# A change to a kernel

A Trainium2 kernel in raw Bass. Each change is traced through the code before it is run; then its result is given, and at the end why.

## The inputs

From the reference program:

~~~python
kernel_name = 'mk_adaln_d1_jaxref_r4_48d38d'
~~~

The reference program's inputs, by name, type and shape:

~~~text
L0_attn_x: float32 [4, 1024, 256]
L0_attn_w_qkv: float32 [768, 256]
L0_attn_b_qkv: float32 [768]
L0_attn_w_o: float32 [256, 256]
L0_attn_b_o: float32 [256]
L0_ffn_gate_weight: float32 [32, 256]
L0_ffn_e_score_correction_bias: float32 [32]
L0_ffn_experts_gate_up: float32 [32, 256, 256]
L0_ffn_experts_down: float32 [32, 256, 128]
L0_ffn_shared_gate_w: float32 [256, 256]
L0_ffn_shared_up_w: float32 [256, 256]
L0_ffn_shared_down_w: float32 [256, 256]
L0_c: float32 [4, 256]
L0_wmod: float32 [256, 1536]
~~~

## The kernel

This version passes the check below. Parts that the changes do not touch are left out, as marked.

~~~python
from contextlib import ExitStack
import concourse.bass as bass
from concourse import mybir
from concourse.alu_op_type import AluOpType as ALU
ACT = mybir.ActivationFunctionType
F32 = mybir.dt.float32
BF16 = mybir.dt.bfloat16
I32 = mybir.dt.int32
AX = mybir.AxisListType
P = 128
B, S, D = 4, 1024, 256
H, HD = 16, 16
T = B * S
KC = D // P
CH = 512
TPC = CH // P
CPB = S // CH
LN_EPS = 1e-5
HG = 4
NG = H // HG
KT = S // P
HALF = P // 2
TERMS = 3
QROWS = TERMS * HD
# ... lines 25 to 27 left out
E, TOPK = 32, 6
GROUPS, TOPG = 8, 4
EPG = E // GROUPS
INTER = 128
SHARED = 256
# ... lines 33 to 39 left out
ROW = D + 2 * E
RES_ROWS = T * TOPK + 2 * E * P
QH = S // 512
# ... lines 43 to 45 left out
LAST = B * CPB - 1
# ... lines 47 to 63 left out
def wait(eng, sem, value):
    if not isinstance(value, int) or value > 0:
        eng.wait_ge(sem, value)
class Chain:
    def __init__(self, eng, sem, base=0):
        self.eng, self.sem, self.count, self.links = eng, sem, base, 0
# ... lines 70 to 96 left out
def load_group(sp, env, b, g, first=0, end=LOADS):
    n = 0
    for r in range(TERMS):
        for q_or_k, (rows, parts) in enumerate((((env.qa, env.qb), Q_PART), ((env.ka, env.kb), K_PART))):
            for x in range(2):
                for to, part in zip(rows, parts):
                    at = HALF * x + HD * r
                    of = ((g % 2) * HG + x * (HG // 2)) * HD
# ... lines 105 to 112 left out
def projection_phase(nc, env):
# ... lines 114 to 118 left out
    with ExitStack() as ctx:
        def sb(name, shape, dt):
            return ctx.enter_context(nc.sbuf_tensor(name, shape, dt))
# ... lines 122 to 143 left out
        psT = ctx.enter_context(nc.psum_tensor("psT", [P, KC, CH], F32))
        psQK = ctx.enter_context(nc.psum_tensor("psQK", [P, QKT, CH], F32))
        psV = ctx.enter_context(nc.psum_tensor("psV", [P, 2, 2, D], F32))
# ... lines 147 to 340 left out
        def _(pe):
            def turn(c, u):
                pe.wait_ge(normed, c + 1)
                wait(pe, modulated, KC * c)
                for k in range(KC):
                    for i in range(TPC):
                        mm = nc.tensor.transpose(psT[:, k, i * P:(i + 1) * P], xhat[:, u, i, k * P:(k + 1) * P],
                                                 env.ident[:])
                    mm.then_inc(turned, 1)
            def queries_keys(c, u):
                pe.wait_ge(modulated, KC * (c + 1))
                for j in range(QKT):
# ... lines 353 to 355 left out
                    for k in range(KC):
                        mm = nc.tensor.matmul(psQK[:, j], env.wqkv[:, j // KC, k, (j % KC) * P:(j % KC) * P + P],
# ... lines 358 to 377 left out
            def values(c, u):
                if isinstance(c, int) and c == 0:
                    pe.wait_ge(rows_ok, 1)
                for n in range(2):
                    wait(pe, v_ok, 2 * (c - 1) + n + 1)
                    for i in range(2):
                        for k in range(KC):
                            mm = nc.tensor.matmul(psV[:, n, i], hT[:, u, k, (2 * n + i) * P:(2 * n + i + 1) * P],
# ... lines 386 to 400 left out
def project_half(pe, env, c, half, to):
# ... lines 402 to 405 left out
    for i in range(TPC // 2):
        at = (half * TPC // 2 + i) * P
        for m in range(KC):
            mm = env.nc.tensor.matmul(out[:, i], env.vals[:, m, at:at + P], env.wo_g[:, m], start=(m == 0),
                                      stop=(m == KC - 1))
    mm.then_inc(env.projected, 1)
def turn_half(pe, env, c, k, to):
    if k == 0:
        pe.wait_ge(env.h2_ok, c + 1)
    for i in range(TPC):
        mm = env.nc.tensor.transpose(to[:, i * P:(i + 1) * P], env.rows_of(c)[:, i, k * P:(k + 1) * P], env.ident[:])
    mm.then_inc(env.turned, 1)
def gate(pe, env, c, to):
    pe.wait_ge(env.h2T_ok, KC * (c + 1))
    for i in range(TPC):
        for k in range(KC):
            mm = env.nc.tensor.matmul(to[:, i * E:(i + 1) * E], env.h2T_of(c)[:, k, i * P:(i + 1) * P], env.gate_w[:, k],
                                      start=(k == 0), stop=(k == KC - 1))
    mm.then_inc(env.gated, 1)
def place(pe, env, c, to):
    pe.wait_ge(env.sel_ok, c + 1)
    t_ = env.nc.tensor
# ... lines 428 to 432 left out
    for i in range(TPC):
        mm = t_.matmul(to[:, TPC * E:(TPC + 1) * E], env.ones[:], env.sel[:, i], start=(i == 0), stop=(i == TPC - 1))
    mm.then_inc(env.placed, 1)
def turned_out(act, env, c, k, of):
    act.wait_ge(env.turned, KC * c + k + 1)
    if k == 0:
        wait(act, env.h2T_out, 16 * min(c, LAST - 1))
    env.nc.scalar.activation(env.h2T_of(c)[:, k], of, ACT.Copy).then_inc(env.h2T_ok, 1)
def half_scores(act, env, c, of):
    act.wait_ge(env.gated, c + 1)
    wait(act, env.sc_ok, c)
    env.nc.scalar.activation(env.bent[:], of[:, 0:TPC * E], ACT.Tanh, scale=0.5).then_inc(env.bent_ok, 1)
def route_part(dve, env, chain, c, d, of):
# ... lines 446 to 448 left out
    def bc(ap, *shape):
        return ap.to_broadcast([P, *shape])
# ... lines 451 to 462 left out
    if d == VALUES:
        dve.wait_ge(env.vals_in, 16 * VALS_LOADS * (c + 1))
        v.tensor_tensor(env.vals[:], env.vals[:], env.inv[:], ALU.mult).then_inc(env.vals_ok, 1)
    elif d in (44, 48):
        half = (d - 44) // 4
        dve.wait_ge(env.projected, 2 * c + half + 1)
        dve.wait_ge(env.biased, c + 1)
        pair = slice(half * TPC // 2, (half + 1) * TPC // 2)
        v.tensor_tensor(env.x2[:, TPC * c + 2 * half:TPC * c + 2 * half + 2], of.rearrange("p (i d) -> p i d", i=2),
                        env.xin[:, pair], ALU.add).then_inc(env.x2_ok, 1)
    elif d == 46:
        dve.wait_ge(env.x2_ok, 2 * c + 1)
# ... lines 475 to 477 left out
    elif d == 50:
        dve.wait_ge(env.x2_ok, 2 * c + 2)
# ... lines 480 to 504 left out
    elif 57 <= d < 57 + 3 * ROUNDS:
        n, part = divmod(d - 57, 3)
# ... lines 507 to 594 left out
def scale_out(dve, env, b):
    v = env.nc.vector
    wait(dve, env.projected, 2 * CPB * b)
    wait(dve, env.biased, CPB * b)
    ga = env.modb[:, b, 0]
    v.tensor_tensor(env.wo_g[:], env.wo[:], ga.unsqueeze(1).to_broadcast([P, KC, D]), ALU.mult).then_inc(env.wo_ok, 1)
    v.tensor_tensor(env.bo_g[:], env.bo_bc[:], ga, ALU.mult).then_inc(env.bo_ok, 1)
def attention_phase(nc, env, block):
    PIECES = HG * (S // P) * 2
    PAIRS = HG // 2
    NGR = B * NG
    ALL = STEPS * NGR
    with ExitStack() as ctx:
        def sb(name, shape, dt):
            return ctx.enter_context(nc.sbuf_tensor(name, shape, dt))
        qa, qb, ka, kb, va = env.qa, env.qb, env.ka, env.kb, env.va
        probs = env.wide[:, GPART * NG:].rearrange("p (n h q) -> p n h q", n=2, h=HG)
# ... lines 612 to 618 stand in the diff
        neg_max_t = sb("neg_max_t", [P, HG * KT], BF16)
        psE = ctx.enter_context(nc.psum_tensor("psE", [P, 2, 2, 512], F32))
        psM = ctx.enter_context(nc.psum_tensor("psM", [P, RING, 512], F32))
        psO = ctx.enter_context(nc.psum_tensor("psO", [P, 512], F32))
        (scored, exp_ok, summed, piece_done, piece_read, max_ready, max_stored, max_there, o_read,
         o_stored, den_in, divided, inv_stored, ch) = (
            env.sem("att_" + n) for n in ("scored", "exp_ok", "summed", "piece_done", "piece_read",
                                          "max_ready", "max_stored", "max_there", "o_read", "o_stored", "den_in", "divided", "inv_stored", "chain"))
        env.inv_stored = inv_stored
        env.exp_ok, env.summed, env.piece_read, env.o_read, env.o_stored = exp_ok, summed, piece_read, o_read, o_stored
        loaded = env.loaded
        pads_built, spare_in, const_in = (env.sem("att_" + n) for n in ("pads_built", "spare_in", "const_in"))
        env.max_stored = max_stored
        env.spare_in = spare_in
# ... lines 633 to 645 left out
        def _(sp):
# ... lines 647 to 657 left out
            def store(group):
                b, g = divmod(group, NG)
                sp.wait_ge(o_read, QH * (group + 1))
                for j in range(HG):
                    at = 2 * HD * j
                    sp.dma_start(env.den_d[b, g, j], o_sb[at + HD:at + HD + 1]).then_inc(o_stored, 16)
                for j in range(HG):
                    at = 2 * HD * j
                    sp.dma_start(env.o_d[b, g * HG + j].rearrange("r d a -> d r a"), o_sb[at:at + HD]
                                 ).then_inc(o_stored, 16)
            def load_sums(group):
                sp.wait_ge(o_stored, 16 * 2 * HG * (group + 1))
                sp.dma_start(den[:], env.den_d[group // NG, group % NG].rearrange("j r a -> (j r) a")).then_inc(den_in, 16)
            def store_inverse(group):
                b, g = divmod(group, NG)
                sp.wait_ge(divided, group + 1)
                sp.dma_start(env.inv_d[b, g * HG:(g + 1) * HG].rearrange("j r d a -> (j r) d a"),
                             inverse[:].unsqueeze(1).to_broadcast([HG * HD, HD, S // HD])).then_inc(inv_stored, 16)
# ... lines 676 to 692 stand in the diff
            for g in range(1, NG):
                load_group(sp, env, 0, g)
            put_max(0)
            for to, of in ((env.wo, env.woT), (env.gate_w, env.gateT), (env.wsg, env.wsgT), (env.wsd, env.wsdT)):
                sp.dma_start(to[:], of.rearrange("(k p) n -> p k n", p=P)).then_inc(const_in, 16)
# ... lines 698 to 701 left out
            spare = env.lists[E * CAP:LIST_ROWS].rearrange("(k p) n -> p k n", p=P)
            for k in range(E):
# ... lines 704 to 714 stand in the diff
                    finish_values(group - 1)
                    b, g = divmod(group - 1, NG)
                    sp.wait_ge(summed, STEPS * group)
                    if b < B - 1:
# ... lines 719 to 721 left out
                if group % 2 and 0 <= c < LAST - 1:
                    store_turned(c)
                if group + 1 < NGR:
# ... lines 725 to 730 stand in the diff
            g = nc.gpsimd
            chain = Chain(pool, env.pool_chain)
            floats = {"allow_small_or_imprecise_dtypes": True}
            g.memset(env.pad_row[:, 0:TARGET], 0.0).then_inc(pads_built, 1)
            g.iota(env.pad_row[:, TARGET:ROW].bitcast(I32), [[P, E]], base=T * TOPK, channel_multiplier=1
                   ).then_inc(pads_built, 1)
            g.iota(spare_to[:], [[P, E], [0, E]], base=T * TOPK + E * P, channel_multiplier=1).then_inc(pads_built, 1)
# ... lines 738 to 754 left out
            def normalise(c):
# ... lines 756 to 765 left out
                g.tensor_tensor(env.rows[:, :, 0:D], env.xhat[:],
                                env.modb[:, b, 1].unsqueeze(1).to_broadcast([P, TPC, D]), ALU.add).then_inc(env.h2_ok, 1)
# ... lines 768 to 774 left out
        def _(dve):
# ... lines 776 to 790 left out
            def divide(group):
                dve.wait_ge(den_in, 16 * (group + 1))
                wait(dve, inv_stored, 16 * group)
# ... lines 794 to 822 left out
        def _(act):
            def copy_out(group, qh):
                act.wait_ge(summed, STEPS * group + KT * (qh + 1))
                if qh == 0:
                    wait(act, o_stored, 16 * 2 * HG * group)
                nc.scalar.activation(o_sb[:, :, qh * 32:(qh + 1) * 32], psO[:].rearrange("p (a r) -> p r a", r=HD),
                                     ACT.Copy).then_inc(o_read, 1)
# ... lines 830 to 850 left out
        def _(pe):
            def piece(group, n):
# ... lines 853 to 856 left out
                rows = slice(HALF * x, HALF * x + QROWS)
# ... lines 858 to 860 left out
            def scores(step, g, s, pair):
                wait(pe, exp_ok, 2 * (step - 1) + pair + 1)
                qh, kt = s // KT, s % KT
                for q, k, rows in ((qa, ka, QROWS + 1), (qb, kb, QROWS)):
                    for x in (0, 1) if pair == 0 else (1, 0):
                        part = slice(HALF * x, HALF * x + rows)
                        mm = nc.tensor.matmul(psE[:, pair, x], k[g][part, pair, kt * P:(kt + 1) * P],
                                              q[g][part, pair, qh * 512:(qh + 1) * 512], start=(q is qa),
                                              stop=(q is qb))
                mm.then_inc(scored, 1)
            def weighted_values(step):
# ... lines 872 to 874 left out
                if kt == 0:
                    wait(pe, o_read, QH * group + qh)
                for h in range(HG):
                    x, pair = divmod(h, PAIRS)
                    mm = nc.tensor.matmul(psO[32 * h:32 * h + 32], va[g][:, kt, 32 * h:32 * h + 32],
                                          probs[:, s % 2, 2 * pair + x], start=(kt == 0), stop=(kt == KT - 1))
                mm.then_inc(summed, 1)
            def route_products(step):
# ... lines 883 to 885 left out
                to = psM[:, slot_of(step)]
# ... lines 887 to 896 left out
            def slot_free(step):
# ... lines 898 to 900 left out
                if w in (PROJECT, PROJECT + 1):
                    pe.wait_ge(env.x2_ok, 2 * c + w - PROJECT + 1)
# ... lines 903 to 914 left out
            for step in range(ALL):
# ... lines 916 to 919 left out
                to, first = pieces_for(step)
                if to < NGR and first == 0:
                    pe.wait_ge(loaded[to % NG], 16 * LOADS * (to // NG + 1))
# ... lines 923 to 938 left out
def scatter_chunk(nc, env, c):
    for i in range(TPC):
        for j in range(TOPK):
            nc.gpsimd.indirect_dma_start(
                env.lists[:, :], bass.IndirectOffsetOnAxis(ap=env.slot6[:, i, j:j + 1], axis=0),
# ... lines 944 to 949 stand in the diff
        def sb(name, shape, dt=F32):
            return ctx.enter_context(nc.sbuf_tensor(name, shape, dt))
        def ps(name, shape, dt=F32):
            return ctx.enter_context(nc.psum_tensor(name, shape, dt))
        past = sb("past", [P, 2, WORD, E])
        past_n = sb("past_n", [P, 2, E])
        tile_e, tile_w = (sb(n, [P, 2, WORD]) for n in ("tile_e", "tile_w"))
        tile_c, tile_r = (sb(n, [P, 2]) for n in ("tile_c", "tile_r"))
# ... lines 958 to 979 stand in the diff
            load_gate_up(sp, env, GU_PART * (NG - 1), E)
            for e in range(0, E, DOWN_PART):
# ... lines 982 to 984 left out
            with sp.Fori(0, E) as e:
                end = sp.value_load(env.pad_slot[0:1, bass.ds(e, 1)], min_val=0, max_val=LIST_ROWS - P)
                sp.dma_start(env.lists[bass.ds(end, P)], env.pad_row[:]).then_inc(env.pads_out, 16)
            sp.wait_ge(table_ok, 1)
            for n in range(2):
                sp.dma_start(env.table_d[n * P:(n + 1) * P], table[:, n]).then_inc(env.table_out, 16)
        @block.gpsimd
        def _(pool):
            pool.wait_ge(env.routed, LAST + 1)
            scatter_chunk(nc, env, LAST)
        @block.scalar
        def _(act):
            a = nc.scalar
            def fetch(n):
# ... lines 999 to 1025 stand in the diff
            chain = Chain(dve, ch)
            link = chain.link
# ... lines 1028 to 1044 stand in the diff
                x2 = env.x2[:, TPC * c:TPC * (c + 1)]
                v.tensor_tensor(x2, psX[:], x2, ALU.add).then_inc(y_read, 1)
            def part(d, of=None):
                route_part(dve, env, steps, LAST, d, of)
            def normalise():
                dve.wait_ge(env.inverted, LAST + 1)
                for i in range(TPC):
                    ins = v.tensor_scalar(env.xhat[:, i], env.x2[:, TPC * LAST + i], env.mean[:, i:i + 1],
                                          env.rstd[:, i:i + 1], ALU.subtract, ALU.mult)
                link(ins)
# ... lines 1055 to 1076 stand in the diff
            link(v.tensor_copy(need_f[:], need_i[:]))
            link(v.tensor_tensor_scan(need_cum[:], env.ones_e[:], need_f[:], 0.0, ALU.mult, ALU.add))
            link(v.tensor_tensor(past[:], bc(need_cum[:].unsqueeze(1).unsqueeze(1), 2, WORD, E),
                                 bc(env.tile_no[:].unsqueeze(3), 2, WORD, E), ALU.is_le))
            v.tensor_reduce(tile_e[:], past[:], AX.X, ALU.add)
            link(v.tensor_tensor(past_n[:], past[:, :, WORD - 1], bc(need_f[:].unsqueeze(1), 2, E), ALU.mult))
# ... lines 1083 to 1085 left out
            link(v.tensor_scalar(tile_c[:], tile_e[:, :, WORD - 1], float(CAP), None, ALU.mult))
            v.scalar_tensor_tensor(out=table[:, :, 0], in0=tile_r[:], scalar=float(P), in1=tile_c[:], op0=ALU.mult,
                                   op1=ALU.add)
# ... lines 1089 to 1150 stand in the diff
    with ExitStack() as ctx:
        def sb(name, shape, dt=F32):
# ... lines 1153 to 1160 stand in the diff
        pair = sb("ex_pair", [P, DEEP, 2], I32)
        mark = env.lists_mark
        psX, psGU, psA, psY = (ctx.enter_context(nc.psum_tensor(n, [P, 2, 512], F32)) for n in (
            "ex_psX", "ex_psGU", "ex_psA", "ex_psY"))
        (place_in, x_done, x_ok, dest_ok, gu_done, silu_ok, act_ok, a_done, a_ok, y_done, y_ok,
         marked, released) = (env.sem("ex_" + n) for n in (
            "place_in", "x_done", "x_ok", "dest_ok", "gu_done", "silu_ok", "act_ok", "a_done", "a_ok",
            "y_done", "y_ok", "marked", "released"))
        rows_in, scattered = ([env.sem(f"ex_{n}{u}") for u in range(DEEP)] for n in ("rows_in", "scattered"))
        env.landed = scattered
# ... lines 1171 to 1180 left out
        def experts(eng):
            words = {}
            def expert(t, u, back):
                k, n = divmod(u - back + WORD - 1, WORD)
                if isinstance(t, int):
                    key = (t - u) // DEEP, k
                else:
                    key = "round", k
                if key not in words:
                    words[key] = eng.value_load(place[0:1, bass.ds(t - u + WORD * k, 1), 1], min_val=0,
                                                max_val=(1 << EBITS * WORD) - 1)
                return (words[key] >> (EBITS * n)) & (E - 1)
            return expert
# ... lines 1194 to 1201 stand in the diff
                if exists(t):
# ... lines 1203 to 1209 stand in the diff
            expert = experts(pe)
            def body(t, u):
                if u == 0 and exists(t - 1):
                    expert(t, u, 1)
                if exists(t):
# ... lines 1215 to 1221 stand in the diff
                    n = (u + 1) % 2
                    e = expert(t, u, 1)
                    pe.wait_ge(x_ok, t)
                    wait(pe, act_ok, t - 2)
                    for k in range(KC):
                        mm = nc.tensor.matmul(psGU[:, n, 0:2 * INTER], xT[:, n, k * P:(k + 1) * P],
                                              gu_w[:, bass.ds(e, 1), k].rearrange("p o n -> p (o n)"),
                                              start=(k == 0), stop=(k == KC - 1))
                    mm.then_inc(gu_done, 1)
                    if u + 1 < DEEP and exists(t):
                        expert(t + 1, u + 1, 1)
                if exists(t - 2):
                    pe.wait_ge(act_ok, t - 1)
                    wait(pe, a_ok, t - 3)
                    nc.tensor.transpose(psA[:, u % 2, 0:P], act_e[:, u % 2], env.ident[:]).then_inc(a_done, 1)
                if exists(t - 3):
                    n = (u + 1) % 2
                    e = expert(t, u, 3)
                    pe.wait_ge(a_ok, t - 2)
                    wait(pe, y_ok, t - 4)
                    nc.tensor.matmul(psY[:, n, 0:D], actT[:, n], down_w[:, bass.ds(e, 1)].rearrange("p o n -> p (o n)"),
                                     start=True, stop=True).then_inc(y_done, 1)
            def wait_rows(eng, t, u):
                eng.wait_ge(rows_in[u], 16 * (t // DEEP + 1) if isinstance(t, int) else (t - u) * (16 // DEEP) + 16)
# ... lines 1246 to 1251 stand in the diff
            def body(t, u):
                if exists(t):
                    act.wait_ge(x_done, t + 1)
                    wait(act, gu_done, t - 1)
                    nc.scalar.activation(xT[:, u % 2], psX[:, u % 2, 0:D], ACT.Copy).then_inc(x_ok, 1)
                if exists(t - 1):
                    n = (u + 1) % 2
                    act.wait_ge(gu_done, t)
                    wait(act, act_ok, t - 2)
                    nc.scalar.activation(silu[:, n], psGU[:, n, 0:INTER], ACT.Silu).then_inc(silu_ok, 1)
            over_steps(act, body)
        @block.vector
        def _(dve):
            expert = experts(dve)
            def body(t, u):
                if exists(t - 2):
                    dve.wait_ge(a_done, t - 1)
                    wait(dve, y_done, t - 4)
                    nc.vector.tensor_copy(actT[:, u % 2], psA[:, u % 2, 0:P]).then_inc(a_ok, 1)
                if exists(t - 1):
                    n = (u + 1) % 2
                    dve.wait_ge(silu_ok, t)
                    wait(dve, a_done, t - 3 + 1)
                    nc.vector.tensor_tensor(act_e[:, n], psGU[:, n, INTER:2 * INTER], silu[:, n],
                                            ALU.mult).then_inc(act_ok, 1)
                if exists(t):
# ... lines 1278 to 1284 stand in the diff
                    dve.wait_ge(y_done, t - 2)
                    n = (u - 3) % DEEP
# ... lines 1287 to 1289 left out
            def wait_round(eng, sem, t, u):
                wait(eng, sem, 16 * (t // DEEP) if isinstance(t, int) else (t - u) * (16 // DEEP))
            dve.wait_ge(place_in, 16)
            over_steps(dve, body)
        @block.gpsimd
        def _(pool):
# ... lines 1296 to 1303 left out
            for u in range(CPB):
                pool.wait_ge(env.scattered[u], 16 * B * TPC * TOPK)
# ... lines 1306 to 1308 left out
def combine_phase(nc, env, block):
# ... lines 1310 to 1312 left out
    with ExitStack() as ctx:
        def sb(name, shape, dt=F32):
            return ctx.enter_context(nc.sbuf_tensor(name, shape, dt))
# ... lines 1316 to 1318 left out
        added, ch = (env.sem("co_" + n) for n in ("added", "chain"))
        six_in, stored = ([env.sem(f"co_{n}{u}") for u in range(BUFS)] for n in ("six_in", "stored"))
# ... lines 1321 to 1354 left out
def declare(nc, env, ctx):
    def sb(name, shape, dt):
        return ctx.enter_context(nc.sbuf_tensor(name, shape, dt))
    def dram(name, shape, dt):
        return nc.dram_tensor(name, shape, dt).ap()
    env.sem = lambda name: ctx.enter_context(nc.semaphore(name))
    env.wide = sb("wide", [P, E * KC * 2 * INTER + E * D], F32)
    env.qa, env.qb, env.ka, env.kb = ([env.wide[:, GPART * g + QPART * n:GPART * g + QPART * (n + 1)].bitcast(BF16)
                                       .rearrange("p (h t) -> p h t", h=HG // 2) for g in range(NG)] for n in range(4))
    env.va = [env.wide[:, GPART * g + 4 * QPART:GPART * (g + 1)].rearrange("p (k n) -> p k n", k=KT) for g in range(NG)]
    env.loaded = [env.sem(f"loaded{g}") for g in range(NG)]
    env.key_ones = env.sem("key_ones")
    env.ident = sb("ident", [P, P], F32)
    env.modc = sb("modc", [P, 2, KC, B], F32)
    env.modb = sb("modb", [P, B, 4, D], F32)
    env.mod_d = dram("modulation", (B, 4 * D), F32)
    env.qk_parts = dram("qk_parts", (2, 3, B, KC, P, S), BF16)
    env.v_d = dram("v_values", (B, NG, P, KT, HG * 2 * HD), F32)
    env.max_d = dram("maxima", (HG * KT, P // 32, 32), BF16)
    env.o_d = dram("o_sums", (B, H, HD, HD, S // HD), F32)
    env.inv_d = dram("inverse_sums", (B, H, HD, HD, S // HD), F32)
    env.den_d = dram("sums", (B, NG, HG, HD, S // HD), F32)
    env.h2T_d = dram("turned", (LAST - 1, P, KC, CH), F32)
    env.lists = dram("lists", (LIST_ROWS, ROW), F32)
    env.table_d = dram("tile_table", (2 * P, 2), I32)
    env.results = dram("results", (RES_ROWS, D), F32)
def declare_projection(nc, env, ctx):
    env.wqkv = ctx.enter_context(nc.sbuf_tensor("wqkv", [P, 3, KC, D], F32))
    env.bqk = ctx.enter_context(nc.sbuf_tensor("bqk", [P, 2, KC], F32))
    env.bv_bc = ctx.enter_context(nc.sbuf_tensor("bv_bc", [P, D], F32))
def declare_routing(nc, env, ctx):
    def sb(name, shape, dt=F32):
        return ctx.enter_context(nc.sbuf_tensor(name, shape, dt))
    for_sb = {"wo": [P, KC, D], "wsd": [P, KC, D], "bo_bc": [P, D], "gate_w": [P, KC, E], "ebias": [P, E],
              "wsg": [P, KC, 2 * SHARED], "pad_row": [P, ROW]}
    env.wo, env.wsd, env.bo_bc, env.gate_w, env.ebias, env.wsg, env.pad_row = (
        sb(name, shape) for name, shape in for_sb.items())
    env.nc = nc
# ... lines 1393 to 1407 stand in the diff
    env.mean, env.diff, env.var, env.minus_half, env.rstd, env.newton, env.wsum, env.wrec, env.tok6 = (
        sb(n, [P, TPC]) for n in ("mean2", "diff2", "var2", "minus_half", "rstd2", "newton2", "wsum", "wrec", "tok6"))
    env.guess = sb("guess", [P, TPC], I32)
    env.sc, env.sfc, env.slot, env.chosen, env.rank = (
        sb(n, [P, TPC, E]) for n in ("sc", "sfc", "slot", "chosen", "rank"))
    env.bent = sb("bent", [P, TPC * E])
    env.masked, env.unmasked = (sb(n, [P, TPC, E + KEYS - TOPK]) for n in ("masked", "unmasked"))
    env.gmax, env.gleft = (sb(n, [P, TPC, GROUPS + KEYS - TOPG]) for n in ("gmax", "gleft"))
    env.gmask, env.top, env.gkeys, env.keys = (sb(n, [P, TPC, KEYS]) for n in ("gmask", "top", "gkeys", "keys"))
    env.sel = sb("sel", [P, TPC, E], BF16)
    env.following = sb("following", [P, 2, E])
    env.list_at, env.ones_e = (sb(n, [P, E]) for n in ("list_at", "ones_e"))
    env.pad_at = sb("pad_at", [P, 1])
    env.before, env.ones = (sb(n, [P, P], BF16) for n in ("before", "ones"))
    env.tile_no = sb("tile_no", [P, 2, WORD])
    env.shift_w = sb("shift_w", [P, WORD])
    env.scattered = [env.sem(f"scattered{u}") for u in range(CPB)]
    (env.vals_in, env.vals_ok, env.wo_ok, env.bo_ok, env.x_in, env.biased, env.projected, env.x2_ok, env.stats_ok,
     env.inverted, env.h2_ok, env.turned, env.h2T_ok, env.h2T_out, env.gated, env.bent_ok, env.sc_ok, env.sel_ok,
     env.placed, env.placed_read, env.routed, env.consts, env.zeroed, env.pool_chain, env.dve_chain, env.gu_in,
     env.down_in, env.pads_known, env.pads_out, env.table_out) = (env.sem("rt_" + n) for n in (
        "vals_in", "vals_ok", "wo_ok", "bo_ok", "x_in", "biased", "projected", "x2_ok", "stats_ok", "inverted",
        "h2_ok", "turned", "h2T_ok", "h2T_out", "gated", "bent_ok", "sc_ok", "sel_ok", "placed", "placed_read",
        "routed", "consts", "zeroed", "pool_chain", "dve_chain", "gu_in", "down_in", "pads_known", "pads_out",
        "table_out"))
# ... lines 1433 to 1440 stand in the diff
        declare_projection(nc, env, projection_ctx)
        projection_phase(nc, env)
# ... lines 1443 to 1480 left out
    env = Env()
    env.x, env.cT, env.wmod, env.wqkvT = aps["x"], aps["cT"], aps["wmod"], aps["wqkvT"]
    env.bqk_d, env.bv_d, env.woT, env.bo_d = aps["bqk_d"], aps["bv_d"], aps["woT"], aps["bo_d"]
    env.gateT, env.ebias_d, env.wsgT, env.wsdT = aps["gateT"], aps["ebias_d"], aps["wsgT"], aps["wsdT"]
    env.guT, env.downT = aps["guT"], aps["downT"]
    env.out = nc.dram_tensor("out_0_dram", (T, D), F32, kind="ExternalOutput").ap()
# ... lines 1487 to 1490 left out
~~~

## The check

Each version is built for the chip and then run in the instruction-level simulator with its race detector on. The run must end, and the outputs must be finite and agree with the reference within bounds. A version can fail by a data race, a semaphore race, a deadlock, NaN or inf, wrong values, a read of memory that it has not written, or a refusal by the build. The simulator fills memory that was never written with NaN and refuses most reads of bytes that still belong to an earlier tile. The race detector takes semaphore waits and drains, with what follows from them, as order. Queue order serves between TensorE's matmuls and transposes, except in the row-tile case below; on another engine it does not order a compute instruction's write after an earlier compute instruction's read, whatever the distance. It also counts as data races, when nothing orders them, two engines on one PSUM bank and 32-partition quadrant, reads included; two matmuls from different row tiles of one tiling mode into one bank and quadrant; and two Pool instructions in which different Q7 cores both read or both write the same 16 partitions, the cores being counted from each operand's start partition. A wait on an engine's compute instruction covers its earlier compute instructions. Most reads of SBUF or PSUM bytes last written under another tensor's name are refused, padding included.

## Change 1, to the kernel above

~~~diff
--- before.py
+++ after.py
@@ -612,7 +612,7 @@
         o_sb = sb("o_sb", [P, HD, S // HD], F32)
         den = sb("den", [HG * HD, S // HD], F32)
         inverse = sb("inverse", [HG * HD, S // HD], F32)
-        spare_to = sb("spare_to", [P, E, E], I32)
+        spare_to = env.h2Ts[:, 0].rearrange("p k t -> p (k t)").bitcast(I32).rearrange("p (e f) -> p e f", e=E)
         piece_max = sb("piece_max", [P, HG * KT, 2], F32)
         row_max = sb("row_max", [P, HG * KT], F32)
         neg_max = sb("neg_max", [P, HG * KT], BF16)
@@ -676,17 +676,13 @@
             def load_x(c):
                 wait(sp, env.x2_ok, 2 * c)
                 sp.dma_start(env.xin[:], x_d[c]).then_inc(env.x_in, 16)
-            def load_values(c):
+            def load_values(c, to, of):
                 b, u = divmod(c, CPB)
-                sp.wait_ge(inv_stored, 16 * 2 * (c + 1))
-                wait(sp, env.projected, 2 * c)
-                wait(sp, env.h2_ok, c)
                 for m in range(KC):
-                    for to, of in ((env.vals, env.o_d), (env.inv, env.inv_d)):
-                        sp.dma_start(
-                            to[:, m].rearrange("p (h a) -> p h a", h=H // CPB),
-                            of[b, u * H // CPB:(u + 1) * H // CPB].rearrange("h (m r) d a -> m (r d) h a", m=KC)[m]
-                            ).then_inc(env.vals_in, 16)
+                    sp.dma_start(
+                        to[:, m].rearrange("p (h a) -> p h a", h=H // CPB),
+                        of[b, u * H // CPB:(u + 1) * H // CPB].rearrange("h (m r) d a -> m (r d) h a", m=KC)[m]
+                        ).then_inc(env.vals_in, 16)
             def store_turned(c):
                 sp.wait_ge(env.h2T_ok, KC * (c + 1))
                 sp.dma_start(env.h2T_d[c], env.h2T[:]).then_inc(env.h2T_out, 16)
@@ -704,11 +700,17 @@
                 sp.dma_start(spare[:, k, 0:TARGET], env.pad_row[:, 0:TARGET]).then_inc(spare_in, 16)
             sp.dma_start(spare[:, :, TARGET:ROW], spare_to[:].bitcast(F32)).then_inc(spare_in, 16)
             def finish_values(group):
+                c = group // 2
                 store(group)
                 load_sums(group)
+                if group % 2:
+                    wait(sp, env.projected, 2 * c)
+                    wait(sp, env.h2_ok, c)
+                    load_values(c, env.vals, env.o_d)
                 store_inverse(group)
                 if group % 2:
-                    load_values(group // 2)
+                    sp.wait_ge(inv_stored, 16 * 2 * (c + 1))
+                    load_values(c, env.inv, env.inv_d)
             for group in range(NGR):
                 c = group // 2 - 1
                 if group:
@@ -725,6 +727,10 @@
                     put_max(group + 1)
                 if group % 2 == 0 and c >= 0:
                     load_x(c + 1)
+            sp.wait_ge(spare_in, 16 * (E + 1))
+            for n in range(2):
+                sp.wait_ge(env.h2T_out, 16 * (n + 1))
+                sp.dma_start(env.h2Ts[:, n], env.h2T_d[n]).then_inc(env.h2T_in[n], 16)
             finish_values(NGR - 1)
         @block.gpsimd
         def _(pool):
@@ -944,6 +950,7 @@
                 env.rows_of(c)[:, i, :], None).then_inc(env.scattered[c % CPB], 16)
 def closing_phase(nc, env, block):
     SC = SHARED // P
+    BANKS = 3
     ORDER = (LAST - 1, *range(LAST - 1), LAST)
     STEPS_ALL = STEPS * B * NG
     with ExitStack() as ctx:
@@ -958,22 +965,25 @@
         table = sb("table", [P, 2, 2], I32)
         total, need_f, need_cum = (sb(n, [P, E]) for n in ("total", "need_f", "need_cum"))
         need_i = sb("need_i", [P, E], I32)
-        act_s = sb("act_s", [P, SC, CH])
+        act_s = [sb("act_s", [P, SC, CH]), env.h2T]
         h2Ts = env.h2Ts
-        psGU = ps("psGU", [P, 3, CH])
+        psGU = ps("psGU", [P, BANKS, CH])
         psX = ps("psX", [P, TPC, D])
         psT = ps("psT2", [P, KC, CH])
         psGP = ps("psGP", [P, (TPC + 1) * E])
-        BANK = {("g", 0): 0, ("u", 0): 1, ("g", 1): 2, ("u", 1): 0}
         (gu_done, silu_ok, a_ok, y_done, y_read, wsd_ok, table_ok, ch) = (env.sem("rt_" + n) for n in (
             "gu_done", "silu_ok", "a_ok", "y_done", "y_read", "wsd_ok", "table_ok", "chain"))
-        h2T_in = [env.sem(f"rt_h2T_in{u}") for u in range(2)]
+        h2T_in = env.h2T_in
         env.y_read, env.table_ok = y_read, table_ok
         def turned_of(n):
             c = ORDER[n]
             return env.h2T_of(c) if c >= LAST - 1 else h2Ts[:, (n - 1) % 2]
         def batch_number(n):
             return sum(ORDER[i] // CPB != ORDER[i - 1] // CPB for i in range(1, n + 1))
+        def first_of_batch(k):
+            return [n for n in range(len(ORDER)) if batch_number(n) == k][0]
+        def bank(n, m, side):
+            return (2 * (SC * n + m) + side) % BANKS
         @block.sync
         def _(sp):
             sp.wait_ge(env.spare_in, 16 * (E + 1))
@@ -999,27 +1009,29 @@
                 if n > 2:
                     act.wait_ge(gu_done, 2 * SC * (n - 1))
                 act.dma_start(h2Ts[:, (n - 1) % 2], env.h2T_d[ORDER[n]]).then_inc(h2T_in[(n - 1) % 2], 16)
-            def gate_shared(n):
+            def gate_shared(n, m):
+                act.wait_ge(gu_done, 2 * (SC * n + m) + 1)
+                if m == 0:
+                    wait(act, y_done, n - 1)
+                a.activation(act_s[n % 2][:, m], psGU[:, bank(n, m, 0)], ACT.Silu).then_inc(silu_ok, 1)
+            for n in range(2):
                 for m in range(SC):
-                    act.wait_ge(gu_done, 2 * (SC * n + m) + 1)
-                    if m == 0:
-                        wait(act, y_done, n)
-                    a.activation(act_s[:, m], psGU[:, BANK["g", m]], ACT.Silu).then_inc(silu_ok, 1)
+                    gate_shared(n, m)
             act.wait_ge(env.h2T_out, 16 * (LAST - 1))
-            act.wait_ge(env.spare_in, 16 * (E + 1))
-            act.wait_ge(env.inv_stored, 16 * B * NG)
-            fetch(1)
-            fetch(2)
-            gate_shared(0)
-            gate_shared(1)
             fetch(3)
+            gate_shared(2, 0)
+            gate_shared(2, 1)
+            fetch(4)
+            gate_shared(3, 0)
             for k in range(KC):
                 turned_out(act, env, LAST, k, psT[:, k])
             half_scores(act, env, LAST, psGP[:])
-            for n in range(2, len(ORDER)):
-                gate_shared(n)
-                if n + 2 < len(ORDER) - 1:
-                    fetch(n + 2)
+            gate_shared(3, 1)
+            for n in range(4, len(ORDER)):
+                if n + 1 < len(ORDER) - 1:
+                    fetch(n + 1)
+                for m in range(SC):
+                    gate_shared(n, m)
         @block.vector
         def _(dve):
             v = nc.vector
@@ -1028,17 +1040,17 @@
             steps = env.steps
             def bc(ap, *shape):
                 return ap.to_broadcast([P, *shape])
-            def scale_shared(n):
-                wait(dve, y_done, n)
-                v.tensor_tensor(env.wsd_g[:], env.wsd[:], bc(env.modb[:, ORDER[n] // CPB, 3].unsqueeze(1), KC, D),
+            def scale_shared(k):
+                n = first_of_batch(k)
+                if k > 1:
+                    dve.wait_ge(y_done, first_of_batch(k - 1))
+                v.tensor_tensor(env.wsd_g[k % 2][:], env.wsd[:], bc(env.modb[:, ORDER[n] // CPB, 3].unsqueeze(1), KC, D),
                                 ALU.mult).then_inc(wsd_ok, 1)
-            def multiply_shared(n):
-                if n == 0 or ORDER[n] // CPB != ORDER[n - 1] // CPB:
-                    scale_shared(n)
-                for m in range(SC):
-                    dve.wait_ge(silu_ok, SC * n + m + 1)
-                    dve.wait_ge(gu_done, 2 * (SC * n + m) + 2)
-                    v.tensor_tensor(act_s[:, m], psGU[:, BANK["u", m]], act_s[:, m], ALU.mult).then_inc(a_ok, 1)
+            def multiply_shared(n, m):
+                dve.wait_ge(silu_ok, SC * n + m + 1)
+                dve.wait_ge(gu_done, 2 * (SC * n + m) + 2)
+                v.tensor_tensor(act_s[n % 2][:, m], psGU[:, bank(n, m, 1)], act_s[n % 2][:, m], ALU.mult
+                                ).then_inc(a_ok, 1)
             def add_shared(n):
                 c = ORDER[n]
                 dve.wait_ge(y_done, n + 1)
@@ -1055,22 +1067,38 @@
                 link(v.tensor_tensor(env.xhat[:], env.xhat[:], bc(env.modb[:, B - 1, 2].unsqueeze(1), TPC, D), ALU.mult))
                 v.tensor_tensor(env.last_rows[:, :, 0:D], env.xhat[:], bc(env.modb[:, B - 1, 1].unsqueeze(1), TPC, D),
                                 ALU.add).then_inc(env.h2_ok, 1)
-            multiply_shared(0)
+            scale_shared(0)
+            scale_shared(1)
+            for n in range(2):
+                for m in range(SC):
+                    multiply_shared(n, m)
+                add_shared(n)
             part(VALUES)
             for d in range(VALUES + 1, 48):
                 part(d, psX[:, 0:TPC // 2].rearrange("p i d -> p (i d)"))
-            for d in range(48, 100):
+            for d in range(48, 56):
                 part(d, psX[:, TPC // 2:TPC].rearrange("p i d -> p (i d)"))
+            multiply_shared(2, 0)
+            for d in range(56, 100):
+                part(d)
             normalise()
-            add_shared(0)
-            multiply_shared(1)
-            for d in range(100, 116):
-                part(d, psGP[:])
-            add_shared(1)
-            for d in range(116, 121):
+            multiply_shared(2, 1)
+            multiply_shared(3, 0)
+            for d in range(100, 112):
+                part(d)
+            for d in (112, 113, 114, 115, 117):
+                part(d)
+            add_shared(2)
+            for d in (116, 118, 119, 120):
                 part(d, psGP[:])
             dve.wait_ge(env.placed_read, LAST + 1)
             v.tensor_tensor(env.pad_slot[:], env.following[:, 0], bc(env.pad_at[:], E), ALU.add).then_inc(env.pads_known, 1)
+            scale_shared(2)
+            multiply_shared(3, 1)
+            for m in range(SC):
+                multiply_shared(4, m)
+            add_shared(3)
+            add_shared(4)
             link(v.tensor_tensor(total[:], env.following[:, 0], env.list_at[:], ALU.subtract))
             link(v.tensor_scalar(need_i[:], total[:], float(P - 1), None, ALU.add))
             link(v.tensor_scalar(need_i[:], need_i[:], P.bit_length() - 1, None, ALU.arith_shift_right))
@@ -1089,62 +1117,72 @@
             link(v.tensor_tensor(tile_w[:], tile_w[:], bc(env.shift_w[:].unsqueeze(1), 2, WORD), ALU.mult))
             with nc.allow_low_precision(reason="whole numbers below 2 ** 20"):
                 v.tensor_reduce(table[:, :, 1], tile_w[:], AX.X, ALU.add).then_inc(table_ok, 1)
-            for n in range(2, len(ORDER)):
-                multiply_shared(n)
+            for n in range(5, len(ORDER)):
+                if first_of_batch(batch_number(n)) == n:
+                    scale_shared(batch_number(n))
+                for m in range(SC):
+                    multiply_shared(n, m)
                 add_shared(n)
         @block.tensor
         def _(pe):
             t_ = nc.tensor
-            def shared_in(n, m):
+            def shared_in(n, m, side):
                 c = ORDER[n]
-                if m == 0 and c < LAST - 1:
+                if m == 0 and side == 0 and c < LAST - 1:
                     pe.wait_ge(h2T_in[(n - 1) % 2], 16 * ((n + 1) // 2))
-                if m == 0 and c == LAST:
+                if m == 0 and side == 0 and c == LAST:
                     pe.wait_ge(env.h2T_ok, KC * (LAST + 1))
-                for side, what in enumerate(("g", "u")):
-                    if m == 0 or what == "u":
-                        wait(pe, a_ok, SC * n)
-                    if m == 1 and what == "u":
-                        pe.wait_ge(silu_ok, SC * n + 1)
-                    for k in range(KC):
-                        mm = t_.matmul(psGU[:, BANK[what, m]],
-                                       env.wsg[:, k, side * SHARED + m * P:side * SHARED + (m + 1) * P], turned_of(n)[:, k],
-                                       start=(k == 0), stop=(k == KC - 1))
-                    mm.then_inc(gu_done, 1)
+                done, kind = divmod(2 * (SC * n + m) + side - BANKS, 2)
+                if done >= 0:
+                    pe.wait_ge(a_ok if kind else silu_ok, done + 1)
+                for k in range(KC):
+                    mm = t_.matmul(psGU[:, bank(n, m, side)],
+                                   env.wsg[:, k, side * SHARED + m * P:side * SHARED + (m + 1) * P], turned_of(n)[:, k],
+                                   start=(k == 0), stop=(k == KC - 1))
+                mm.then_inc(gu_done, 1)
             def shared_out(n):
                 pe.wait_ge(wsd_ok, batch_number(n) + 1)
                 pe.wait_ge(a_ok, SC * (n + 1))
                 wait(pe, y_read, n)
                 for i in range(TPC):
                     for m in range(SC):
-                        mm = t_.matmul(psX[:, i], act_s[:, m, i * P:(i + 1) * P], env.wsd_g[:, m], start=(m == 0),
-                                       stop=(m == SC - 1))
+                        mm = t_.matmul(psX[:, i], act_s[n % 2][:, m, i * P:(i + 1) * P],
+                                       env.wsd_g[batch_number(n) % 2][:, m], start=(m == 0), stop=(m == SC - 1))
                 mm.then_inc(y_done, 1)
+            def rest_in(n):
+                for m, side in ((0, 1), (1, 0), (1, 1)):
+                    shared_in(n, m, side)
             pe.wait_ge(env.exp_ok, 2 * STEPS_ALL)
+            shared_in(0, 0, 0)
+            rest_in(0)
+            shared_in(1, 0, 0)
             pe.wait_ge(env.piece_read, 2 * HG * KT * B * NG)
             pe.wait_ge(env.placed_read, LAST)
-            shared_in(0, 0)
-            shared_in(0, 1)
-            pe.wait_ge(env.o_read, QH * B * NG)
+            shared_out(0)
+            rest_in(1)
+            shared_in(2, 0, 0)
+            shared_out(1)
+            pe.wait_ge(y_read, 2)
             for half in range(2):
                 project_half(pe, env, LAST, half, psX[:, half * TPC // 2:(half + 1) * TPC // 2].rearrange("p i d -> p (i d)"))
-            pe.wait_ge(env.x2_ok, 2 * (LAST + 1))
-            shared_out(0)
-            shared_in(1, 0)
-            shared_in(1, 1)
+            rest_in(2)
+            shared_in(3, 0, 0)
             for k in range(KC):
                 turn_half(pe, env, LAST, k, psT[:, k])
+            shared_in(3, 0, 1)
+            pe.wait_ge(env.o_read, QH * B * NG)
             gate(pe, env, LAST, psGP[:])
-            shared_out(1)
-            shared_in(2, 0)
+            pe.wait_ge(env.x2_ok, 2 * (LAST + 1))
+            shared_out(2)
+            shared_in(3, 1, 0)
             pe.wait_ge(env.bent_ok, LAST + 1)
             place(pe, env, LAST, psGP[:])
-            shared_in(2, 1)
-            shared_out(2)
-            for n in range(3, len(ORDER)):
-                for m in range(SC):
-                    shared_in(n, m)
-                shared_out(n)
+            shared_in(3, 1, 1)
+            for n in range(4, len(ORDER)):
+                shared_in(n, 0, 0)
+                shared_out(n - 1)
+                rest_in(n)
+            shared_out(LAST)
 def expert_phase(nc, env, block):
     DEEP = 8
     STEPS = TILES + 3
@@ -1153,8 +1191,8 @@
             return ctx.enter_context(nc.sbuf_tensor(name, shape, dt))
         gu_w = env.gu_w
         down_w = env.down_w
-        place = sb("place", [1, 2 * P, 2], I32)
-        rows = sb("ex_rows", [P, DEEP, ROW])
+        place = env.wo_g[0:1].rearrange("o k d -> o (k d)").bitcast(I32).rearrange("o (t n) -> o t n", n=2)
+        rows = [(env.rows if u < TPC else env.last_rows)[:, u % TPC] for u in range(DEEP)]
         xT = sb("ex_xT", [P, 2, D])
         silu, act_e, actT = (sb(n, [P, 2, INTER]) for n in ("ex_silu", "ex_act", "ex_actT"))
         y = env.vals_inv[:].rearrange("p n k t -> p (n k t)").rearrange("p (n d) -> p n d", n=DEEP)
@@ -1194,8 +1232,7 @@
         @block.sync
         def _(sp):
             sp.wait_ge(env.table_out, 16 * 2)
-            sp.wait_ge(env.y_read, LAST + 1)
-            sp.dma_start(place[:], env.table_d.unsqueeze(0)).then_inc(place_in, 16)
+            sp.dma_start(place, env.table_d.unsqueeze(0)).then_inc(place_in, 16)
             sp.wait_ge(place_in, 16)
             sp.wait_ge(marked, 1)
             def body(t, u):
@@ -1203,7 +1240,7 @@
                     row = sp.value_load(place[0:1, bass.ds(t, 1), 0], min_val=0, max_val=LIST_ROWS - P)
                     wait(sp, x_done, t - DEEP + 1)
                     wait(sp, dest_ok, t - DEEP + 1)
-                    sp.dma_start(rows[:, u], env.lists[bass.ds(row, P)]).then_inc(rows_in[u], 16)
+                    sp.dma_start(rows[u], env.lists[bass.ds(row, P)]).then_inc(rows_in[u], 16)
             over_steps(sp, body)
         @block.tensor
         def _(pe):
@@ -1215,7 +1252,7 @@
                     wait_rows(pe, t, u)
                     wait(pe, x_ok, t - 1)
                     for k in range(KC):
-                        mm = nc.tensor.transpose(psX[:, u % 2, k * P:(k + 1) * P], rows[:, u, k * P:(k + 1) * P],
+                        mm = nc.tensor.transpose(psX[:, u % 2, k * P:(k + 1) * P], rows[u][:, k * P:(k + 1) * P],
                                                  env.ident[:])
                     mm.then_inc(x_done, 1)
                 if exists(t - 1):
@@ -1246,6 +1283,7 @@
             pe.wait_ge(place_in, 16)
             pe.wait_ge(env.gu_in, 16 * NG)
             pe.wait_ge(env.down_in, 16 * (E // DOWN_PART))
+            pe.wait_ge(env.y_read, LAST + 1)
             over_steps(pe, body)
         @block.scalar
         def _(act):
@@ -1278,7 +1316,7 @@
                     e = expert(t, u, 0)
                     dve.wait_ge(x_done, t + 1)
                     wait_round(dve, scattered[u], t, u)
-                    both = rows[:, u, D:ROW].rearrange("p (k e) -> p k e", k=2)
+                    both = rows[u][:, D:ROW].rearrange("p (k e) -> p k e", k=2)
                     nc.vector.tensor_copy(pair[:, u].unsqueeze(2), both[:, :, bass.ds(e, 1)].bitcast(I32)
                                           ).then_inc(dest_ok, 1)
                 if exists(t - 3):
@@ -1393,15 +1431,17 @@
     env.x2 = sb("x2", [P, T // P, D])
     env.gu_w = env.wide[:, 0:E * KC * 2 * INTER].rearrange("p (e k n) -> p e k n", e=E, k=KC)
     env.down_w = env.wide[:, E * KC * 2 * INTER:].rearrange("p (e n) -> p e n", e=E)
-    env.rows = sb("rows", [P, TPC, ROW])
+    env.rows, env.last_rows = (sb(n, [P, TPC, ROW]) for n in ("rows", "last_rows"))
     env.slot6 = sb("slot6", [P, TPC, TOPK], I32)
     env.pad_slot = sb("pad_slot", [P, E], I32)
     env.lists_mark = sb("lists_mark", [P, 2])
-    env.wo_g, env.wsd_g = (sb(n, [P, KC, D]) for n in ("wo_g", "wsd_g"))
+    env.wo_g = sb("wo_g", [P, KC, D])
     env.bo_g = sb("bo_g", [P, D])
     env.vals_inv = sb("vals_inv", [P, 2, KC, CH])
     env.vals, env.inv = env.vals_inv[:, 0], env.vals_inv[:, 1]
     env.h2T = sb("h2T", [P, KC, CH])
+    env.h2Ts = sb("h2Ts", [P, 2, KC, CH])
+    env.h2T_in = [env.sem(f"rt_h2T_in{u}") for u in range(2)]
     env.xin = sb("xin2", [P, TPC, D])
     env.xhat = env.vals.rearrange("p k n -> p (k n)").rearrange("p (i d) -> p i d", i=TPC)
     env.stats = sb("stats2", [P, TPC, 6])
@@ -1433,8 +1473,7 @@
     env.h2T_of = lambda c: env.h2T[:] if c < LAST else env.xin[:].rearrange("p i d -> p (i d)").rearrange("p (k t) -> p k t", k=KC)
     env.rows_of = lambda c: env.rows if c < LAST else env.last_rows
 def declare_closing(nc, env, ctx):
-    env.h2Ts = ctx.enter_context(nc.sbuf_tensor("h2Ts", [P, 2, KC, CH], F32))
-    env.last_rows = ctx.enter_context(nc.sbuf_tensor("last_rows", [P, TPC, ROW], F32))
+    env.wsd_g = [ctx.enter_context(nc.sbuf_tensor("wsd_g", [P, KC, D], F32)), env.wo]
 def build(nc, env, ctx):
     declare(nc, env, ctx)
     with ExitStack() as projection_ctx:
~~~

### Trace

1. Hunks in order.
- 612: `spare_to` becomes an I32 view of `env.h2Ts[:, 0]`; the attention phase loses a 4096 B tensor.
- 676, 700: `load_values` is split into `vals` and `inv` loads; the waits on `projected`, `h2_ok` and `inv_stored` move with them.
- 725: SP loads `h2Ts[:, 0..1]` and increments `env.h2T_in`.
- 944, 958: `act_s` becomes a list of a new tensor and `env.h2T`; `BANK` becomes `bank(n, m, side)`.
- 999: the ACT order is new; `act.wait_ge(env.spare_in...)`, `act.wait_ge(env.inv_stored...)`, `fetch(1)` and `fetch(2)` go.
- 1028 to 1076: `scale_shared` goes by batch, the DVE order is new, and part 117 comes before part 116.
- 1089: the PE order is new, with ring waits on `psGU`.
- 1153 to 1278: `place` is a view of `wo_g`, `rows` are views of `rows` and `last_rows`, and the `y_read` wait moves to PE.
- 1393, 1433: `last_rows` and `h2Ts` move to routing, `wsd_g` moves to `declare_closing`, and `wsd_g[1]` is `env.wo`.

2. `spare_to`: E*E = 1024 words, and KC*CH = 1024, so the shape fits. Pool's iota writes it under the name `h2Ts`. SP's `sp.wait_ge(spare_in, 16 * (E + 1))` precedes the load into `h2Ts[:, 0]`. Closed by that wait.

3. `load_values`: `vals` needs `o_d`. In `finish_values`, `load_sums` first waits for `o_stored` at 16*2*HG*(group+1), so the sums have landed. `xhat` shares the bytes of `vals`, and `wait(sp, env.h2_ok, c)` stands before the load. The `inv` load waits for `inv_stored` at 32*(c+1). DVE waits for every load of the chunk. Both halves hold.

4. `h2T_in`: ORDER = (6,0,1,2,3,4,5,7). SP loads chunks 0 and 1 into slots 0 and 1, for n = 1 and 2. `fetch(3)` waits for gu_done 8, so n = 1 has been read; `fetch(4)` waits for 12; `fetch(5)` for 16; `fetch(6)` for 20. PE waits for 16, 32 and 48 on slot 0. Each later increment follows a PE step that came after the earlier wait, so no two loads fill one count.

5. Ring of three banks, with piece i = 4n+2m+side. i = 3 gives done 0, kind 0: silu_ok 1, bank 0. i = 4 gives done 0, kind 1: a_ok 1, bank 1. i = 15 gives piece 12: silu_ok 7. The last, i = 31, gives piece 28: silu_ok 15. Each wait names the reader of the same bank.

6. Could the new orders deadlock? PE runs i0 to i4 and needs silu 1 and a 1; ACT gates (0,0) at gu 1, and DVE multiplies at gu 2. `shared_out(0)` needs a 2, which comes from i3. `rest_in(1)` needs silu 3, which ACT gives at gu 5. `shared_out(1)` needs a 4. Then y_read reaches 2 and the projection runs. i12 needs a 5, which is `multiply_shared(2, 0)`, placed before parts 56 onward. i13 needs silu 6. `shared_out(2)` needs a 6, which is before parts 100 onward. i15 needs silu 7. `scale_shared(2)` waits for y_done 1. No cycle shows. Whether part 117 may run before 116 rests on left-out lines.

7. `wsd_g`: the batch firsts are n = 0, 1, 3, 5, 7. k = 2 rewrites slot 0 after y_done 1, k = 3 rewrites slot 1 after 3, and k = 4 rewrites slot 0 after 5. Each covers the last use of its slot. `act_s[1]` is `h2T`: the gate of (1,0) waits for gu_done 5, after the four matmul groups that read `h2T`. Ordered.

8. What did the removed ACT waits protect, and does anything still need it? `o_sb`, `den`, `inverse` and the rest live in the attention ExitStack; the closing tensors come after it. Per partition the attention tensors are o_sb 4096, den 256, inverse 256, piece_max 256, row_max 128, neg_max 64 and neg_max_t 64, in all 5120 B.

9. Do the closing tensors overlap them? Printed long-lived tensors in the old version: wide 98304, x2 32768, modb 16384, vals_inv 8192, and so on, about 192.4 KB in all. With old `h2Ts` and `last_rows` (13312) plus old attention (9216), that is about 214.9 KB, above the roughly 208 KiB (212992 B) that the Trainium skill's SBUF page leaves usable. So `declare_closing` cannot have been live beside attention; its tensors reuse the bytes. The old waits on `spare_in` and `inv_stored` before `fetch(1)` agree.

10. Layout now, from the attention base, with a stack allocator: wsd_g 0 to 2048, past 1024 (WORD 4), past_n 256, the tile and table tensors about 96, and total, need_f, need_cum, need_i 512. `act_s[0]` thus starts near 3936 to 4032 and spans 4096 B. `den` is at 4096 to 4352 and `inverse` at 4352 to 4608. In the old layout `act_s` stood behind 13312 more bytes, past the end of the attention tensors. The new total of about 211.7 KB equals the old closing total, so space is no new fault.

11. Is the first write of `act_s` ordered? ACT runs `a.activation(act_s[n % 2][:, m], ...)` for (0,0) after `act.wait_ge(gu_done, 1)`. That PE piece waits only for `pe.wait_ge(env.exp_ok, 2 * STEPS_ALL)` and its ring start. Neither needs group 15's sums. Meanwhile SP runs `finish_values(NGR - 1)`: it stores `o_sb`, loads `den` by DMA after `o_stored`, DVE divides into `inverse`, and SP stores `inverse`. No semaphore from that chain is on ACT's path; the chain can only lie behind ACT's `copy_out`. So the `act_s[:, 0]` write, about bytes 4000 to 6000, is concurrent with the DMA write of `den`, with DVE's accesses and with the DMA read of `inverse`.

12. By contrast, `wsd_g` lies over `o_sb`, but DVE writes it after its own `divide(15)`, which waits for den_in and hence for all `o_stored`; that one closes.

13. Expert phase: `place` over `wo_g` follows `table_out`, which follows DVE's waits on the last projection. `rows` loads follow `marked`; the wait on all `scattered` is printed in Pool's code, but the instruction that increments `marked` is left out. PE's `y_read` wait orders ACT and DVE through `x_done`. No fault shows.

14. Weighing: the ring, fetch and batch counts hold, and no deadlock shows. The fault is the dropped `inv_stored` wait before the first `act_s` write, now that `act_s` has slid onto `den` and `inverse`. Nothing orders them on any schedule, so the race detector should report it first; wrong values would be a consequence. The remaining doubt is the left-out end of the ACT and build code. The forecast is a data race.

Verdict before the run: it fails with a data race (chance of passing: 17 in 100).

### Result

The version read memory that it had not written, or went out of bounds.

~~~text
RuntimeError: Attempt to read data for sbuf tensor o_sb (id: 85) accessed memory that's potentially conflicting with
  - act_s (line 958, 
~~~

## Trying a fix

Step 11 found it. The message, cut after `act_s (line 958,`, shows SP's read of `o_sb` meeting `act_s`: step 10's start near 3936 to 4032 lies below `o_sb`'s end at 4096. The `inv_stored` count of 256, before the first gate, covers `o_sb`, `den` and `inverse`.

~~~diff
--- before.py
+++ after.py
@@ -1015,4 +1015,5 @@
                     wait(act, y_done, n - 1)
                 a.activation(act_s[n % 2][:, m], psGU[:, bank(n, m, 0)], ACT.Silu).then_inc(silu_ok, 1)
+            act.wait_ge(env.inv_stored, 16 * B * NG)
             for n in range(2):
                 for m in range(SC):
~~~

The last inverse store follows `divided`, `den_in` and the full `o_stored` count, so every access to the three tensors precedes the gates. ACT's `copy_out` and DVE's `divide(15)` belong to the attention phase, and SP's last waits need nothing from the closing gates, so no cycle appears. No space is added. The remaining risk is a hidden fault in the new part order or the expert views over left-out lines. Chance of passing: 80 in 100.

The patched version passed the check.

The run confirms that the restored wait ends the refusal, and no further fault showed; the patched version was not run on a chip. The patch cures the fault. ACT's first gates give up their overlap with the last inverse store. "Step 11 found it" is too broad: that step names the stores of `o_sb` but does not count `o_sb` among the tensors that `act_s` overlaps. WORD, SP as reader and the placing of `divide(15)` and `copy_out` rest on left-out lines or inference.

## Why change 1 failed

The check refuses most reads of bytes last written under another tensor's name. Before the change, `act.wait_ge(env.inv_stored, 16 * B * NG)` kept ACT's first gate behind the last sum and inverse stores; the patch restores that. The change also moved `h2Ts` and `last_rows` to the routing scope, which on step 10's layout puts `act_s` over the end of `o_sb` and over `den` and `inverse`.

A chip's results could be harmed too: the Trainium skill's overview page calls unsynchronised concurrent access to one memory a real hazard, and the DMA could store `act_s` values as attention sums.

The trace in hindsight. Step 11 found the missing order but paired `act_s` only with `den` and `inverse`. Its own start, "about bytes 4000", and step 10's 3936 to 4032 lie below 4096, inside `o_sb`. The first reader in the chain is `sp.dma_start(env.den_d[b, g, j], o_sb[...])`, with the `o_d` stores behind it. `load_sums` comes only after those.

Step 14 then assumed that the race report comes first. The printed rules allow both reports, and the refusal of stale names was the one that came.

Step 12 closed `wsd_g` over `o_sb` on DVE having run `divide(15)` earlier. The printed code defines `divide` but shows no call to it. The order still follows unless a left-out line calls it late: `part(VALUES)` waits on `vals_in`, the last `inv` loads need `inv_stored` from `store_inverse(15)`, which waits on `divided`, and no printed closing DVE line before `part(VALUES)` divides. The patched version adds no wait on DVE before `scale_shared(0)` and passed, which agrees with step 12.

Step 10's "13312 more bytes" leaves out the 2048 B of `wsd_g` that now stand in front: on its layout `act_s` moves from 15200 to 3936, which is 11264 B.

To carry over. When buffers move between allocation scopes and waits are removed, recompute which earlier tensor each reused buffer overlaps, and check its first write against the last access of that tensor, by an engine or a DMA. If a read can come later under the old name, expect this check's stale-name refusal as well as a race.
